# A change to a kernel

A Trainium2 kernel in raw Bass. Each change is traced through the code before it is run; then its result is given, and at the end why.

## The inputs

From the reference program:

~~~python
kernel_name = 'mk_flamingo_gated_d1_seqx_r4_c88f54'
~~~

The reference program's inputs, by name, type and shape:

~~~text
x: float32 [32, 112, 256]
ctx_1024: float32 [32, 375, 256]
g_xattn: float32 [1]
g_ffn: float32 [1]
L0_xattn_Wq: float32 [256, 256]
L0_xattn_bq: float32 [256]
L0_xattn_Wk: float32 [256, 256]
L0_xattn_bk: float32 [256]
L0_xattn_Wv: float32 [256, 256]
L0_xattn_bv: float32 [256]
L0_xattn_Wo: float32 [256, 256]
L0_xattn_bo: float32 [256]
L0_xattn_w1: float32 [64, 3]
L0_xattn_b1: float32 [64]
L0_xattn_w2: float32 [64, 64]
L0_xattn_b2: float32 [64]
L0_xattn_w3: float32 [1, 64]
L0_xattn_b3: float32 [1]
L0_ffn_w_gate: float32 [1024, 256]
L0_ffn_w_up: float32 [1024, 256]
L0_ffn_w_down: float32 [256, 1024]
~~~

## The kernel

This version passes the check below. Parts that the changes do not touch are left out, as marked.

~~~python
import math
from contextlib import ExitStack
import concourse.bass as bass
from concourse import mybir
F32 = mybir.dt.float32
BF16 = mybir.dt.bfloat16
ALU = mybir.AluOpType
ACT = mybir.ActivationFunctionType
AX = mybir.AxisListType
B, SQ, SK, D = 32, 112, 375, 256
H, DK = 16, 16
P = 128
C = D // P
HG = P // DK
KC = 3
KR = P
KEYS = [min(KR, SK - c * KR) for c in range(KC)]
SKP = KC * KR
VW = 32
F = 1024
FC = F // P
DH = 64
LOG_T_MIN, LOG_T_MAX = math.log(0.1), math.log(10.0)
EPS = 1e-5
ROUND = 1.5 * 2.0 ** 23
FLT_MAX = 3.4028234663852886e38
TWO_ONES = 1.0 + 0x3F80 / 2.0 ** 23
PARTS = 3
K_STACK = [0, 1, 2, 0, 1, 0]
STACK = len(K_STACK) * DK
MROW = STACK
SLOTS = 8
RING = 4
KRING = 6
CRING = 6
VRING = 3
SRING = 8
K_AHEAD = 2
Q_AHEAD = 2
V_LAG = 2
BACK = 26
O_LAG = 4
P_LAG = 5
LN_GROUPS = [(0, 1), (1, 4), (4, 10)]
HOMED = 4
LN2 = math.log(2.0)
TILES = B * SQ // P
GROUP = 2
EARLY_TILES = 22
EARLY_GROUPS = EARLY_TILES // GROUP
HRING, XRING, T_LAG, Y_LAG, YRING = 4, 8, 2, 5, 4
ON_DVE = 6
XSC_MIN = 1e-5 * math.sqrt(EPS)
GROUPS = TILES // GROUP
TAIL = SLOTS * B + 2
def gated_block(nc, x_d, ctx_d, cst, out_d):
    qbounce = nc.dram_tensor("qbounce", (KRING, PARTS, DK * H, SQ), BF16).ap()
    x2_d = nc.dram_tensor("x2_dram", (B, SQ, D), F32).ap()
    x2_rows = x2_d.rearrange("b s d -> (b s) d")
    out_rows = out_d.rearrange("b s d -> (b s) d")
    es = ExitStack()
    with es:
        def sb(name, shape, dt=F32):
            return es.enter_context(nc.sbuf_tensor(name, shape, dt))
        def ps(name, shape, dt=F32):
            return es.enter_context(nc.psum_tensor(name, shape, dt))
        def sem(name):
            return es.enter_context(nc.semaphore(name))
# ... lines 69 to 72 left out
        w2t, w3b = sb("w2t_sb", [DH, DH]), sb("w3b_sb", [DH, P])
        b1, b2, b3 = sb("b1_sb", [DH, 1]), sb("b2_sb", [DH, 1]), sb("b3_sb", [P, 1])
        gx, tg, ln2 = sb("gx_sb", [P, 1]), sb("tg_sb", [P, 1]), sb("ln2_sb", [P, 1])
        ident, identb = sb("ident_sb", [P, P]), sb("identb_sb", [P, P], BF16)
# ... lines 77 to 91 left out
        nmp, nmr, nmt = sb("nmp", [SQ, PARTS, H], BF16), sb("nmr", [SQ, H]), sb("nmt", [PARTS * H, SQ], BF16)
# ... lines 93 to 96 left out
        hid1, hid2 = sb("hid1", [DH, 2 * H]), sb("hid2", [DH, 2 * H])
# ... lines 98 to 104 left out
        xt = sb("xt", [P, 2, D])
        LN_REST = LN_GROUPS[-1][1]
        PAIRS = (B - LN_REST) // 2
        x_in_pt = pt[0:SQ, :, :, :].rearrange("s a c q -> s (a c q)")
        passing = [x2[:, :, :], xt[0:SQ, :, :], xm[:, :, :]]
        def x_row(b):
            return x_in_pt[:, b * D:(b + 1) * D]
        FW = D * F // P
# ... lines 113 to 118 left out
        st2, mv2 = sb("st2", [P, TILES, 6]), sb("mv2", [P, TILES, 2])
# ... lines 120 to 129 left out
        def roomy(ring, elements, bf16=False):
            first = room_at[0]
            each = elements // 2 if bf16 else elements
            room_at[0] = first + ring * each
            view = room.ap().bitcast(BF16) if bf16 else room.ap()
            scale = 2 if bf16 else 1
            return [view[:, scale * (first + i * each):scale * (first + (i + 1) * each)] for i in range(ring)]
# ... lines 137 to 139 left out
        def halves(n):
            return [slice(0, F // 2), slice(F // 2, F)] if n == TILES - 1 else [slice(0, F)]
        def need(k):
            return (P * k + P - 1) // SQ
        def xqt(k):
            slot = k % EARLY_TILES
            home, at = (in_kp, slot) if slot < 17 else (in_kf, slot - 17)
            return home[:, at * D:(at + 1) * D].rearrange("p (c r) -> p c r", c=C)
        p_s = [ps(f"p_s{i}", [P, 2, 512]) for i in range(2)]
        p_t = [ps(f"p_t{i}", [P, 512]) for i in range(2)]
        p_o = ps("p_o", [P, 512])
        p_m = ps("p_m", [P, 512])
        RIDE, RIDE_H, RIDE_G = SK, H // 4 * SQ, H // 4 * SQ + 2 * H
        ride = [p_s[i][:, :, RIDE:RIDE + SQ] for i in range(2)]
        o_acc = p_o[:, 0:H // 4 * SQ].rearrange("p (g q) -> p g q", q=SQ)
        t_m = p_o.ap().bitcast(BF16)[0:PARTS * H, 2 * RIDE_H:2 * RIDE_H + SQ]
        t_h1 = p_o[0:DH, RIDE_H:RIDE_H + 2 * H]
        t_h2 = p_o[0:DH, RIDE_G:RIDE_G + 2 * H]
        t_h3 = p_o[:, RIDE_H:RIDE_H + 2 * H]
        OT_AT, XT_AT = 2, 0
        V_AT = {6: (0, V_LAG), 7: (1, V_LAG), 0: (2, V_LAG + 1)}
        V_COPY_AT = {7: (0, V_LAG), 0: (1, V_LAG + 1), 1: (2, V_LAG + 1)}
        last_ride = p_t[1][:, 0:C * SQ].rearrange("p (c q) -> p c q", c=C)
        tail_ride = p_s[0][:, 1, 0:C * SQ].rearrange("p (c q) -> p c q", c=C)
        p_g, p_u = p_s[0], p_s[1]
        p_y = [p_o, p_m]
        def st_home(r, i):
            return p_s[1][:, i, :] if r + BACK >= TAIL and r % 2 == 1 else p_t[i][:, :]
        def ride_of(t, m5):
            return last_ride if m5 == B - 1 else tail_ride if t >= TAIL else ride[t % 2]
        def p_xq(i):
            home = p_s[0].ap().bitcast(BF16).rearrange("p b k -> p (b k)") if i < EARLY_GROUPS else p_t[1].ap().bitcast(BF16)
            return home[:, 0:GROUP * D].rearrange("p (g c r) -> p g c r", g=GROUP, c=C)
# ... lines 173 to 176 left out
        s_pbn, s_pag = sem("s_pairs_bn"), sem("s_pairs_aggr")
# ... lines 178 to 180 left out
        s_x2d = [sem(f"s_x2_in_dram{i}") for i in range(2)]
        s_ctx = [sem(f"s_ctx{i}") for i in range(CRING)]
        s_pre, s_ln, s_lnq = sem("s_setup_dve"), sem("s_ln_dve"), sem("s_ln_sqrt")
# ... lines 184 to 192 left out
        s_mp, s_mpx, s_mt, s_mtc, s_mrow = sem("s_m_split"), sem("s_m_chain"), sem("s_m_transposed"), sem("s_m_copied"), sem("s_m_rows")
        s_feat, s_fx, s_fr = sem("s_feats"), sem("s_feat_chain"), sem("s_feat_recip")
        s_h1, s_g1, s_h2, s_g2, s_h3, s_lt, s_ltx, s_c = (sem(f"s_mlp_{i}") for i in ("h1", "g1", "h2", "g2", "h3", "logt", "clip", "c"))
        s_st, s_e2, s_pv, s_oc = sem("s_scores_t"), sem("s_exp2"), sem("s_pv"), sem("s_o_copied")
# ... lines 197 to 201 left out
        s_xl2 = [sem(f"s_f_stat_tile{i}") for i in range(2)]
        s_bn2, s_ln2, s_sq2 = sem("s_f_bn"), sem("s_f_ln"), sem("s_f_sqrt")
        s_gl = [sem(f"s_f_x_group{i}") for i in range(2)]
        s_ag, s_gx, s_gr, s_gk, s_gq, s_gt, s_gc, s_gs = (sem(f"s_f_x_{i}") for i in ("means", "chain", "rounded", "clipped", "quant", "transposed", "copied", "scales"))
# ... lines 206 to 212 left out
        WEIGHTS = 11
        PRP_ONES, PRP_ROWS, PRP_LN2, PRP_VA = 1, 3, 4, 4 + VRING
        WQ, IDB, TGBO, W1B = 2, 3, 4, 7
        WRAW_AT, ABS_AT, TOT_AT, VA_AT = (6, 0, 3), (13, 7, 10), 14, 19
        SCALE_AT, LEVELS_AT, SCALED = (18, 15, 16), (21, 16, 18), (3, 1, 2)
        PAIR_AT, PAIR_BN, PAIR_AGGR, ROWS_AT = 2, 8, 9, 9
        TN_TOT, TN_SCALE, TN_TGD = 2, 3, 4
        LN_DONE = 4 * len(LN_GROUPS)
        LN_VPE, LN_ALL = LN_DONE + 1, LN_DONE + 2
        LN_AT, LN_SQRT_AT, LN_RSTD_AT = (None, -16, -6), (None, -13, -4), (None, None, -4)
        FIRST_STACK, X2_AT = -10, -8
        REST_VAR, REST_SQRT, REST_RSTD = PAIR_AT + 3 * PAIRS + 5, PAIR_AT + 3 * PAIRS + 6, PAIR_AT + 3 * PAIRS + 8
        def ln_group(x):
            return next(i for i, (first, end) in enumerate(LN_GROUPS) if first <= x < end)
        def pair_at(t, lag):
            j, off = divmod(t - PAIR_AT - lag, 3)
            return j if off == 0 and 0 <= j < PAIRS else None
        def count(per_batch, n, extra=0):
            return per_batch * n + extra
        def ring_count(per_use, n, ring):
            return per_use * (n // ring + 1)
        ORDER = ["V2", "Q", "K0", "OP", "K1", "OB", "V0", "V1"]
        OF = {"Q": Q_AHEAD, "V0": -V_LAG, "V1": -V_LAG, "V2": -V_LAG - 1, "OP": -P_LAG, "K0": K_AHEAD, "K1": K_AHEAD, "OB": -O_LAG}
        FIRST, FIRST_KEYS = 2, {-16: (0, 0), -14: (0, 1), -12: (1, 0), -10: (1, 1)}
        def k_home(f, c):
            return p_t[c] if f < FIRST else p_m
        def active(piece, n):
            return 0 <= n + OF[piece] < B
        def emptied(piece, n):
            b = n + OF[piece]
            return {
                "Q": (s_qc, count(1, b, 1)),
                "V0": (s_vc, count(3, b, 1)), "V1": (s_vc, count(3, b, 2)), "V2": (s_vc, count(3, b, 3)),
                "K0": (s_kc, count(2, b, 1)), "K1": (s_kc, count(2, b, 2)),
                "OB": (s_on, count(1, b, 1)), "OP": (s_x2, count(1, b, 1)),
            }[piece]
        def before(piece, n):
            at = ORDER.index(piece)
            while n >= -K_AHEAD:
                at -= 1
                if at < 0:
                    n, at = n - 1, SLOTS - 1
                if n >= -K_AHEAD and active(ORDER[at], n) and not (ORDER[at] in ("K0", "K1") and n + K_AHEAD < FIRST):
                    return emptied(ORDER[at], n)
            return None
        def pair_of(n):
            return n % 2 == 0 and 2 <= n <= B
        BETWEEN = {SLOTS * (B + 3) + 4: 0, SLOTS * (B + 3) + 6: 1, SLOTS * (B + 3) + 7: 2, SLOTS * (B + 4) + 1: 3, SLOTS * (B + 4) + 3: 4, SLOTS * (B + 4) + 5: 5, SLOTS * (B + 5) + 6: 6}
        X_AT, SQ_AT = TAIL, 7
        VAR_AT, SQRT_AT, RSTD_AT, RSTD_LATE = SLOTS * B + 6, SLOTS * B + 7, SLOTS * (B + 3) + 2, 18
        LATE_AT = {8: EARLY_GROUPS, 11: EARLY_GROUPS + 1, 14: EARLY_GROUPS + 2}
        def group_at(t, lag):
            i, odd = divmod(t - X_AT - lag, 2)
            return i if odd == 0 and 0 <= i < EARLY_GROUPS else None
        def timeline(slot, tile):
            for t in range(-SLOTS * K_AHEAD, SLOTS * (B + P_LAG + 1) + 7):
                slot(t)
                if t in BETWEEN:
                    tile(BETWEEN[t])
            for s in range(len(BETWEEN), TILES + Y_LAG + 3):
                tile(s)
        block = es.enter_context(nc.Block())
        @block.sync
        def _(sp):
            def load_ctx(b):
                sp.dma_start(ctxt[:, b % CRING], ctx_d[b].rearrange("(c p) k -> p c k", p=P)).then_inc(s_ctx[b % CRING], 16)
            def load_xa(b):
                sp.dma_start(xa[:, b % 2, :], x_d[b]).then_inc(s_xa[b % 2], 16)
            def load_w(dst, name, done):
                sp.dma_start(dst[:, :, :], cst[name].rearrange("(c p) o -> p c o", p=P)).then_inc(done, 16)
            def load_x(i):
                first, end = LN_GROUPS[i]
                sp.dma_start(x_in_pt[:, first * D:end * D].rearrange("s (b d) -> s b d", d=D), x_d[first:end].rearrange("b s d -> s b d")).then_inc(s_xs[i], 16)
# ... lines 286 to 292 left out
            def load_pair(j):
                if j >= len(passing):
                    sp.wait_ge(s_pbn, count(1, j - len(passing), 1))
                b = LN_REST + 2 * j
                sp.dma_start(passing[j % len(passing)], x_d[b:b + 2].rearrange("b s d -> s b d")).then_inc(s_xp[j % len(passing)], 16)
            def stack_first():
                for i, part in sorted(enumerate(K_STACK), key=lambda s: s[1]):
                    if i == part:
                        sp.wait_ge(*((s_kx, 1), (s_kx, 3), (s_kp2, 1))[part])
                    if i == 1:
                        bounce_q(0)
                    dst = kst[0][i * DK:(i + 1) * DK].rearrange("d (h c) k -> d h c k", c=C)[:, :, 0, 0:SK]
                    sp.dma_start(dst, kp[:, 0, 0, part, :]).then_inc(s_kst[0], 16)
            def stack_k(f, c):
                sp.wait_ge(s_kp2, count(2, f, c + 1))
                for i, part in enumerate(K_STACK):
                    dst = kst[f % KRING][i * DK:(i + 1) * DK].rearrange("d (h c) k -> d h c k", c=C)[:, :, c, 0:SK]
                    sp.dma_start(dst, kp[:, f % 2, c, part, :]).then_inc(s_kst[f % KRING], 16)
            def bounce_q(f):
                sp.wait_ge(s_qp2, count(1, f, 1))
                sp.dma_start(qbounce[f % KRING].rearrange("r (p c) q -> p r (c q)", c=C),
                             qp[:, f % 2].rearrange("p r c q -> p r (c q)")).then_inc(s_qd, 16)
            def load_group(i):
                if i >= 2:
                    sp.wait_ge(s_gx, count(4, i - 2, 1))
                for g in range(GROUP):
                    k = GROUP * i + g
                    sp.dma_start(xl[:, i % 2, g, :], x2_rows[P * k:P * (k + 1)]).then_inc(s_gl[i % 2], 16)
            def slot(t):
# ... lines 322 to 336 left out
                if p == 5 and 0 <= n - 4 < B:
# ... lines 338 to 340 left out
                    else:
                        sp.wait_ge(s_pbn, PAIRS - 2)
                    sp.dma_start(xm[:, m % 2, :], x_d[m]).then_inc(s_xm[m % 2], 16)
                if p == 5 and 0 <= n - P_LAG < B:
                    m5 = n - P_LAG
                    sp.wait_ge(s_x2, count(1, m5, 1))
                    sp.dma_start(x2_d[m5], x2[:, m5 % 2, :]).then_inc(s_x2d[m5 % 2], 16)
                if t == FIRST_STACK:
                    stack_first()
# ... lines 350 to 368 left out
                if j is not None:
                    load_pair(j)
                if 1 <= t - ROWS_AT + 1 < KRING:
                    if t == ROWS_AT:
                        sp.wait_ge(s_prp, PRP_ROWS)
                    sp.dma_start(kst[t - ROWS_AT + 1][MROW:MROW + PARTS], kst[0][MROW:MROW + PARTS]).then_inc(s_ones, 16)
                b = n - P_LAG - 1
                if p == 6 and 0 <= b < B:
                    sp.wait_ge(s_x2d[b % 2], ring_count(16, b, 2))
                    for k in range(TILES):
                        if need(k) == b:
                            if k >= 2:
                                sp.wait_ge(s_bn2, count(1, k - 2, 1))
                            else:
                                sp.wait_ge(s_pbn, PAIRS)
                            sp.dma_start(xt[:, k % 2, :], x2_rows[P * k:P * (k + 1)]).then_inc(s_xl2[k % 2], 16)
                i = group_at(t, -3)
                if i is not None:
                    if i == 0:
                        sp.wait_ge(s_vmm, count(3, 27, 3))
                    load_group(i)
            def tile(s):
# ... lines 391 to 403 left out
                if 0 <= n < TILES:
                    if n == 0:
                        sp.wait_ge(s_st, 2 * SLOTS * B)
                    if n >= XRING:
                        sp.wait_ge(s_yo, count(1, n - XRING, 1))
                    sp.dma_start(xr[n % XRING], x2_rows[P * n:P * (n + 1)]).then_inc(s_xr[n % XRING], 16)
                if s + 1 in LATE_AT:
                    load_group(LATE_AT[s + 1])
# ... lines 412 to 491 left out
                    def upto(i):
                        pool.wait_ge(s_fx, 9 * (j - 1) + i)
# ... lines 494 to 552 left out
            def quant_group(i):
                pool.wait_ge(s_gr, count(1, i, 1))
                if i == 0:
                    pool.wait_ge(s_qd, 16 * B)
                nc.gpsimd.tensor_scalar(fxn[:, i % 2], fxn[:, i % 2], ROUND + 127.0, ROUND - 128.0, ALU.min, ALU.max).then_inc(s_gk, 1)
                pool.wait_ge(s_gk, count(1, i, 1))
                if i >= 2:
                    pool.wait_ge(s_gt, count(1, i - 2, 1))
                nc.gpsimd.tensor_scalar(fxq[:, i % 2], fxn[:, i % 2], 1.0, -ROUND, ALU.mult, ALU.add).then_inc(s_gq, 1)
# ... lines 562 to 582 left out
        def _(dve):
            steps = [0]
            def chain(ins, done, at):
                steps[0] += 1
                ins.then_inc(done, 1)
                dve.wait_ge(done, at)
            def ln_stats(i):
                first, end = LN_GROUPS[i]
                dve.wait_ge(s_xs[i], 16)
                for b in range(first, end):
                    last = nc.vector.bn_stats(st1[:, b], x_row(b))
                chain(last, s_ln, count(4, i, 1))
                for b in range(first, end):
                    last = nc.vector.bn_aggr(mv[:, b], st1[:, b])
                chain(last, s_ln, count(4, i, 2))
                chain(nc.vector.tensor_scalar(vpe[0:SQ, first:end], mv[:, first:end, 1], EPS, None, ALU.add), s_ln, count(4, i, 3))
            def ln_rstd(i):
                first, end = LN_GROUPS[i]
                dve.wait_ge(s_lnq, i + 1)
                chain(nc.vector.reciprocal(rstd[:, first:end], sdev[0:SQ, first:end]), s_ln, count(4, i, 4))
# ... lines 603 to 608 left out
            def split_first_q():
                lo, mid, hi = (qp[:, 0, i] for i in range(PARTS))
                chain(nc.vector.tensor_copy(hi, qf[:, :, :]), s_qx, 1)
                dve.wait_ge(s_qs, 1)
                chain(nc.vector.tensor_tensor(qf[:, :, :], qf[:, :, :], hi, ALU.subtract), s_qx, 2)
                chain(nc.vector.tensor_copy(mid, qf[:, :, :]), s_qx, 3)
                nc.vector.tensor_tensor(lo, qf[:, :, :], mid, ALU.subtract).then_inc(s_qp2, 1)
            def split_first_k():
                hi, mid, lo = (kp[:, 0, 1, i] for i in range(PARTS))
                dve.wait_ge(s_kc, 2)
                chain(nc.vector.tensor_copy(hi, kf[:, 1]), s_kd, 1)
                chain(nc.vector.tensor_tensor(kf[:, 1], kf[:, 1], hi, ALU.subtract), s_kd, 2)
                chain(nc.vector.tensor_copy(mid, kf[:, 1]), s_kd, 3)
                dve.wait_ge(s_kp2, 1)
                nc.vector.tensor_tensor(lo, kf[:, 1], mid, ALU.subtract).then_inc(s_kp2, 1)
            def setup(t):
                for i in range(1, len(LN_GROUPS)):
                    if t == LN_AT[i]:
                        ln_stats(i)
                    if t == LN_RSTD_AT[i]:
                        ln_rstd(i)
                if t == -14:
                    split_first_q()
                    split_first_k()
                    ln_rstd(1)
                    dve.wait_ge(s_xt, 1)
                    nc.vector.tensor_scalar(xn[:, :], x_row(1), mv[:, 1, 0:1], rstd[:, 1:2], ALU.subtract, ALU.mult).then_inc(s_xn, 1)
                if t == -6:
                    dve.wait_ge(s_k, 16)
                    chain(nc.vector.tensor_copy(identb[:, :], ident[:, :]), s_pre, IDB)
                if t == 13:
                    dve.wait_ge(s_w, 16 * WEIGHTS)
                    dve.wait_ge(s_pra, 1)
                    chain(nc.vector.tensor_scalar(bo[:, :], bo[:, :], tg[:, 0:1], None, ALU.mult), s_pre, TGBO)
                    for j, s in enumerate((1.0 / (SQ * SK), -1.0 / SQ, 1.0 / (SQ * (SK - 1.0) * (SK // 2) ** 2))):
                        chain(nc.vector.tensor_scalar(w1b[:, j], w1b[:, j], s, None, ALU.mult), s_pre, TGBO + 1 + j)
                j = pair_at(t, PAIR_BN - PAIR_AT)
                if j is not None:
                    b = LN_REST + 2 * j
                    dve.wait_ge(s_xp[j % len(passing)], ring_count(16, j, len(passing)))
                    for i in range(2):
                        last = nc.vector.bn_stats(st1[:, b + i], passing[j % len(passing)][:, i, :])
                    last.then_inc(s_pbn, 1)
                j = pair_at(t, PAIR_AGGR - PAIR_AT)
                if j is not None:
                    b = LN_REST + 2 * j
                    dve.wait_ge(s_pbn, count(1, j, 1))
                    for i in range(2):
                        last = nc.vector.bn_aggr(mv[:, b + i], st1[:, b + i])
                    last.then_inc(s_pag, 1)
                if t == REST_VAR:
                    dve.wait_ge(s_pag, PAIRS)
                    nc.vector.tensor_scalar(vpe[0:SQ, LN_REST:B], mv[:, LN_REST:B, 1], EPS, None, ALU.add).then_inc(s_ln, 1)
                if t == REST_RSTD:
                    dve.wait_ge(s_lnq, len(LN_GROUPS) + 1)
                    nc.vector.reciprocal(rstd[:, LN_REST:B], sdev[0:SQ, LN_REST:B]).then_inc(s_ln, 1)
            def slot(t):
                n, p = divmod(t, SLOTS)
                m, m5 = n - O_LAG, n - P_LAG
                def copy_v(b, ch):
                    if ch == 0 and b == 0:
                        dve.wait_ge(s_prp, PRP_VA)
                    if ch == 0 and b >= VRING:
                        dve.wait_ge(s_pv, count(4, b - VRING, 4))
                    dve.wait_ge(s_vmm, count(3, b, ch + 1))
                    nc.vector.tensor_tensor(va[b % VRING][0:KEYS[ch], ch, :, 0:DK], p_m[0:KEYS[ch], 0:D].rearrange("k (h d) -> k h d", d=DK),
                                            bv[0:KEYS[ch], :].rearrange("k (h d) -> k h d", d=DK), ALU.add).then_inc(s_vc, 1)
                if p in V_COPY_AT:
                    ch, lag = V_COPY_AT[p]
                    if 0 <= n - lag < B:
                        copy_v(n - lag, ch)
                if p == 2 and 0 <= n + Q_AHEAD < B:
                    b = n + Q_AHEAD
                    dve.wait_ge(s_qmm, count(1, b, 1))
                    if b > 0:
                        dve.wait_ge(s_qp2, count(1, b))
# ... lines 685 to 688 left out
                if p == 4 and 0 <= m5 < B:
                    dve.wait_ge(s_op, count(1, m5, 1))
                    dve.wait_ge(s_xb, count(1, m5, 1))
                    if m5 >= 2:
                        dve.wait_ge(s_x2d[m5 % 2], ring_count(16, m5 - 2, 2))
                    nc.vector.scalar_tensor_tensor(out=x2[:, m5 % 2, :], in0=p_m[0:SQ, 0:D], scalar=tg[0:SQ, 0:1], in1=xm[:, m5 % 2, :],
                                                   op0=ALU.mult, op1=ALU.add).then_inc(s_x2, 1)
# ... lines 696 to 715 left out
                    dve.wait_ge(s_s, count(SLOTS, n, p + 1))
                if p == OT_AT and 0 <= m5 < B:
                    dve.wait_ge(s_ott, count(1, m5, 1))
                    if m5 > 0:
                        dve.wait_ge(s_op, count(1, m5))
                    nc.vector.tensor_copy(ot[:, :, :], ride_of(t, m5)).then_inc(s_otc, 1)
                if p == XT_AT and 0 <= n + Q_AHEAD < B:
                    x = n + Q_AHEAD
                    dve.wait_ge(s_xt, count(1, x, 1))
                    if x > 0:
                        dve.wait_ge(s_qmm, count(1, x))
                    nc.vector.tensor_copy(xnt[:, :, :], ride[t % 2]).then_inc(s_xtc, 1)
                if 0 <= t < SLOTS * B:
                    nc.vector.tensor_reduce(nm[:, n % RING, 2 * p:2 * p + 2], p_s[t % 2][0:SQ, :, 0:SK], axis=AX.X, op=ALU.max,
                                            negate=True).then_inc(s_max, 1)
                b = n - P_LAG - 2
                if p == 5 and 0 <= b < B:
                    for k in range(TILES):
                        if need(k) == b:
                            dve.wait_ge(s_xl2[k % 2], ring_count(16, k, 2))
                            nc.vector.bn_stats(st2[:, k, :], xt[:, k % 2, :]).then_inc(s_bn2, 1)
                if p == 6 and 0 <= b < B:
                    for k in range(TILES):
                        if need(k) == b:
                            dve.wait_ge(s_bn2, k + 1)
                            nc.vector.bn_aggr(mv2[:, k], st2[:, k]).then_inc(s_ag, 1)
                setup(t)
                if t == TOT_AT:
                    dve.wait_ge(s_tot, 1)
                    nc.vector.tensor_scalar(wtot[:, :], p_t[0][:, 0:3], 1.0 / (D * F), None, ALU.mult).then_inc(s_tn, 1)
                    dve.wait_ge(s_tn, 1)
                    nc.vector.tensor_scalar(wtot[:, :], wtot[:, :], 1e-5, None, ALU.max).then_inc(s_tn, 1)
                    dve.wait_ge(s_tn, TN_TOT)
                    nc.vector.reciprocal(wscale[:, :], wtot[:, :]).then_inc(s_tn, 1)
# ... lines 750 to 761 left out
            def rows_var(first, end, j):
                dve.wait_ge(s_ag, end)
                nc.vector.tensor_scalar(vpe2[:, first:end], mv2[:, first:end, 1], EPS, None, ALU.add).then_inc(s_ln2, 1)
            def rows_scale(first, end, j):
                dve.wait_ge(s_sq2, j + 1)
                nc.vector.reciprocal(rstd2[:, first:end], sdev2[:, first:end]).then_inc(s_ln2, 1)
                dve.wait_ge(s_ln2, count(3, j, 2))
                dve.wait_ge(s_gx, count(4, end // GROUP))
                nc.vector.tensor_tensor(rstd2[:, first:end], rstd2[:, first:end], xsc[:, first:end], ALU.mult).then_inc(s_ln2, 1)
                dve.wait_ge(s_ln2, count(3, j, 3))
                nc.vector.tensor_scalar(gsc[:, first:end], rstd2[:, first:end], wtot[:, 0:1], None, ALU.mult).then_inc(s_gs, 1)
                nc.vector.tensor_scalar(usc[:, first:end], rstd2[:, first:end], wtot[:, 1:2], None, ALU.mult).then_inc(s_gs, 1)
            def x_group(i):
                of = slice(GROUP * i, GROUP * (i + 1))
# ... lines 776 to 791 left out
            def copy_group(i):
                dve.wait_ge(s_gt, count(1, i, 1))
                if i == 0:
                    dve.wait_ge(s_kp2, count(2, B - 1, 2))
                    for b in (B - 2, B - 1):
                        dve.wait_ge(s_kst[b % KRING], ring_count(192, b, KRING))
                for g in range(GROUP):
                    k = GROUP * i + g
                    if k >= EARLY_TILES:
                        dve.wait_ge(s_u, count(1, k - EARLY_TILES, 1))
                    last = nc.vector.tensor_copy(xqt(k), p_xq(i)[:, g])
                last.then_inc(s_gc, 1)
# ... lines 804 to 847 left out
        def _(act):
            def load_w(dst, name, done):
                act.dma_start(dst[:, :, :], cst[name].rearrange("(c p) o -> p c o", p=P)).then_inc(done, 16)
            def load(dst, name, done):
                act.dma_start(dst[:, :], cst[name]).then_inc(done, 16)
            def root(first, end):
                nc.scalar.activation(sdev[0:SQ, first:end], vpe[0:SQ, first:end], ACT.Sqrt).then_inc(s_lnq, 1)
            def stack_first():
                act.wait_ge(s_prp, PRP_ONES + 1)
                for i, part in sorted(enumerate(K_STACK), key=lambda s: s[1]):
                    if i == part:
                        act.wait_ge(*((s_kd, 1), (s_kd, 3), (s_kp2, 2))[part])
                    dst = kst[0][i * DK:(i + 1) * DK].rearrange("d (h c) k -> d h c k", c=C)[:, :, 1, 0:SK]
                    act.dma_start(dst, kp[:, 0, 1, part, :]).then_inc(s_kst[0], 16)
# ... lines 862 to 869 left out
            def slot(t):
# ... lines 871 to 891 left out
                def copy_k():
                    c = (p - 3) // 2
                    if f == 0 and c == 0:
                        act.wait_ge(s_bk, 16)
                    act.wait_ge(s_kmm, count(2, f, c + 1))
                    if f > 0:
                        act.wait_ge(s_kp2, count(2, f - 1, c + 1))
                    nc.scalar.activation(kf[:, c], k_home(f, c)[:, 0:SK], ACT.Identity, bias=bk[:, c:c + 1],
                                         accum_out=sumk[:, f % SRING, c:c + 1]).then_inc(s_kc, 1)
# ... lines 901 to 907 left out
                if p == 7 and pair_of(n):
                    act.wait_ge(s_h2, n // 2)
                    if n > 2:
                        act.wait_ge(s_h3, n // 2 - 1)
                    nc.scalar.activation(hid2[:, :], t_h2, ACT.Gelu, bias=b2[:, 0:1]).then_inc(s_g2, 1)
                if t == REST_SQRT:
                    act.wait_ge(s_ln, LN_VPE)
# ... lines 915 to 918 left out
                if p == 0 and pair_of(n - 1):
                    act.wait_ge(s_h3, (n - 1) // 2)
                    if n > 3:
                        act.wait_ge(s_ltx, (n - 1) // 2 - 1)
                    nc.scalar.activation(lt[:, :], t_h3, ACT.Identity, bias=b3[:, 0:1]).then_inc(s_lt, 1)
                if p == 2 and pair_of(n - 1):
                    if n == 3:
                        act.wait_ge(s_prp, PRP_LN2)
                    act.wait_ge(s_ltx, (n - 1) // 2)
                    r0 = (n - 3) % RING
                    nc.scalar.activation(ct[:, r0:r0 + 2].rearrange("p b h -> p (b h)"), ltc[:, :], ACT.Exp, scale=-1.0, bias=ln2[:, 0:1]).then_inc(s_c, 1)
                if p == 2 and 0 <= n - 1 < B:
                    b = n - 1
                    act.wait_ge(s_mt, count(1, b, 1))
                    if b > 0:
                        act.wait_ge(s_mrow, count(16, b))
                    nc.scalar.copy(nmt[:, :], t_m).then_inc(s_mtc, 1)
                if p == 4 and 0 <= m < B:
                    act.wait_ge(s_pv, count(4, m, 4))
                    if m > 0:
                        act.wait_ge(s_ob, count(1, m))
                    nc.scalar.copy(oa[:, :, :], o_acc).then_inc(s_oc, 1)
                r = t - BACK - 1
                if 0 <= r < SLOTS * B:
# ... lines 943 to 948 left out
                        if h == 0 and nr % 2 == 0:
                            act.wait_ge(s_c, nr // 2 + 1)
                        if r == 0 and i == 0:
                            act.wait_ge(s_fw, 3)
                        nc.scalar.activation(pt[:, (2 * r + i) % 8], st_home(r, i)[:, 0:KC * SQ].rearrange("k (c q) -> k c q", c=KC), ACT.Exp,
                                             scale=ct[:, nr % RING, h:h + 1]).then_inc(s_e2, 1)
                if 0 <= t - 1 < SLOTS * B:
                    ne, pe_ = divmod(t - 1, SLOTS)
                    act.wait_ge(s_max, count(SLOTS, ne, pe_ + 1))
                    if t - 1 >= 2:
                        act.wait_ge(s_bn, count(SLOTS, ne, pe_ - 1))
                    for i in range(2):
                        h = 2 * pe_ + i
# ... lines 962 to 983 left out
            def round_group(i):
                act.wait_ge(s_gx, count(4, i, 4))
                for g in range(GROUP):
                    k = GROUP * i + g
                    last = nc.scalar.activation(fxn[:, i % 2, g], fxn[:, i % 2, g], ACT.Copy, scale=xinv[:, k:k + 1], bias=ROUND)
                last.then_inc(s_gr, 1)
# ... lines 990 to 1021 left out
        def _(pe):
            pe.wait_ge(s_prp, PRP_ONES)
            for _ in range(12):
                nc.tensor.matmul(p_t[0][:, 0:P], ones, ones, start=True, stop=True)
            def take(piece, n):
                free = before(piece, n)
                if free is not None:
                    pe.wait_ge(*free)
            def first_key(f, c):
                if f == 0 and c == 0:
                    pe.wait_ge(s_wk, 16)
                if c == 0:
                    pe.wait_ge(s_ctx[f], 16)
                if f > 0:
                    pe.wait_ge(s_kc, count(2, f - 1, c + 1))
                for k in range(C):
                    last = nc.tensor.matmul(p_t[c][:, 0:SK], wk[:, k, c * P:(c + 1) * P], ctxt[:, f, k, :], start=(k == 0), stop=(k == C - 1))
                last.then_inc(s_kmm, 1)
            def slot(t):
# ... lines 1041 to 1043 left out
                if t >= 2:
                    pe.wait_ge(s_e1, min(t - 1, SLOTS * B))
                if p == OT_AT and 0 <= m5 < B:
                    pe.wait_ge(s_ong, count(1, m5, 1))
                    if m5 == B - 1:
                        pe.wait_ge(s_e2, 2 * SLOTS * B)
                    for c in range(C):
                        last = nc.tensor.transpose(ride_of(t, m5)[:, c, :], ong[:, c * P:(c + 1) * P], ident[0:SQ, 0:SQ])
                    last.then_inc(s_ott, 1)
                if p == XT_AT and 0 <= n + Q_AHEAD < B:
                    x = n + Q_AHEAD
                    if x == 0:
                        pe.wait_ge(s_k, 16)
                    else:
                        pe.wait_ge(s_xtc, count(1, x))
                    pe.wait_ge(s_xn, count(1, x, 1))
                    for c in range(C):
# ... lines 1061 to 1064 left out
                if 0 <= t < SLOTS * B:
                    if p == 0:
                        pe.wait_ge(s_kst[n % KRING], ring_count(192, n, KRING))
                        pe.wait_ge(s_qst[n % KRING], ring_count(48, n, KRING))
                    for i in range(2):
                        h = 2 * p + i
# ... lines 1071 to 1073 left out
                g = r - 2
                def pv():
                    ng, pg = divmod(g, SLOTS)
                    grp = pg // 2
                    pe.wait_ge(s_e2, count(2 * SLOTS, ng, 4 * grp + 4))
                    if grp == 0:
                        pe.wait_ge(s_vc, count(3, ng, 3))
                        if ng > 0:
                            pe.wait_ge(s_oc, count(1, ng))
                    for c in range(KC):
                        for i in range(4):
                            last = mm(o_acc[VW * i:VW * (i + 1), grp, :], va[ng % VRING][0:KEYS[c], c, 4 * grp + i, :], pt[0:KEYS[c], (2 * (g - 1) + i) % 8, c, :],
                                      start=(c == 0), stop=(c == KC - 1))
                    last.then_inc(s_pv, 1)
                def scores_t():
                    nr, pr = divmod(r, SLOTS)
                    if pr == 0:
                        pe.wait_ge(s_mrow, count(16, nr, 16))
                        if nr == 0:
                            pe.wait_ge(s_prp, PRP_ROWS)
                            pe.wait_ge(s_ones, 16 * (KRING - 1))
                            pe.wait_ge(s_tn, 1)
                    for i in range(2):
                        h = 2 * pr + i
                        same = r - 1 if t <= TAIL else r - 2
                        if t == TAIL + 1:
                            pe.wait_ge(s_e1, SLOTS * B)
                        elif r > 0:
                            pe.wait_ge(s_e2, 2 * same + i + 1)
                        for c in range(KC):
                            last = mm(st_home(r, i)[:, c * SQ:(c + 1) * SQ], kst[nr % KRING][:, h, c * KR:(c + 1) * KR], qst[nr % KRING][:, h, :], start=True, stop=True)
                        last.then_inc(s_st, 1)
                weighted = 0 <= g < SLOTS * B and g % 2 == 1
                if 0 <= r < SLOTS * B and t >= TAIL:
                    scores_t()
                if p == 1 and pair_of(n - 1):
                    pe.wait_ge(s_lt, (n - 1) // 2)
                if p == 3 and 0 <= n - 1 < B:
                    pe.wait_ge(s_mtc, count(1, n - 1, 1))
                if weighted and p != 7:
                    pv()
                if p == 1 and 0 <= n - 1 < B:
                    if n == 1:
                        pe.wait_ge(s_pre, IDB)
                    if 0 <= n - O_LAG - 1:
                        pe.wait_ge(s_oc, min(n - O_LAG, B))
                    pe.wait_ge(s_mp, count(1, n - 1, 1))
                    nc.tensor.transpose(t_m, nmp[:, :, :].rearrange("q r h -> q (r h)"), identb[0:SQ, 0:SQ]).then_inc(s_mt, 1)
                if p == 5 and pair_of(n):
                    j = n // 2
                    if j == 1:
                        pe.wait_ge(s_pre, W1B)
                    if 0 <= m:
                        pe.wait_ge(s_oc, min(count(1, m, 1), B))
                    pe.wait_ge(s_mtc, count(1, n - 1, 1))
                    pe.wait_ge(s_feat, 2 * j)
                    pe.wait_ge(s_fx, 9 * j)
                    r0 = (n - 2) % RING
                    mm(t_h1, w1b[:, 0], prodm[:, :, :, :].rearrange("p b h c -> p (b h c)"), start=True, stop=False)
                    mm(t_h1, w1b[0:SQ, 1], nm[:, r0:r0 + 2].rearrange("q b h -> q (b h)"), start=False, stop=False)
                    mm(t_h1, w1b[0:SQ, 2], fd[:, :], start=False, stop=True).then_inc(s_h1, 1)
                if p == 7 and pair_of(n):
                    pe.wait_ge(s_g1, n // 2)
                    mm(t_h2, w2t[:, :], hid1[:, :], start=True, stop=True).then_inc(s_h2, 1)
                if p == 1 and active("Q", n):
                    take("Q", n)
                    if n + Q_AHEAD == 0:
                        pe.wait_ge(s_pre, WQ)
                    pe.wait_ge(s_xtc, count(1, n + Q_AHEAD, 1))
                    for c in range(C):
                        for k in range(C):
                            last = mm(p_m[:, c * SQ:(c + 1) * SQ], wq[:, k, c * P:(c + 1) * P], xnt[:, k, :], start=(k == 0), stop=(k == C - 1))
                    last.then_inc(s_qmm, 1)
                if p in V_AT and active(f"V{V_AT[p][0]}", n):
                    ch, lag = V_AT[p]
                    v = n - lag
                    take(f"V{ch}", n)
                    if v == 0 and ch == 0:
                        pe.wait_ge(s_w, 16 * WEIGHTS)
                    for k in range(C):
                        last = mm(p_m[0:KEYS[ch], 0:D], ctxt[:, v % CRING, k, ch * KR:ch * KR + KEYS[ch]], wv[:, k, :], start=(k == 0), stop=(k == C - 1))
                    last.then_inc(s_vmm, 1)
                if p == 3 and active("OP", n):
                    take("OP", n)
                    pe.wait_ge(s_otc, count(1, m5, 1))
                    for k in range(C):
                        last = mm(p_m[0:SQ, 0:D], ot[:, k, :], wo[:, k, :], start=(k == 0), stop=(k == C - 1))
                    last.then_inc(s_op, 1)
                if t in FIRST_KEYS and p != XT_AT:
                    first_key(*FIRST_KEYS[t])
                if p in (2, 4) and f >= FIRST and active("K0", n):
                    c = (p - 2) // 2
                    take(f"K{c}", n)
                    if c == 0:
                        pe.wait_ge(s_ctx[f % CRING], ring_count(16, f, CRING))
                    for k in range(C):
                        last = mm(p_m[:, 0:SK], wk[:, k, c * P:(c + 1) * P], ctxt[:, f % CRING, k, :], start=(k == 0), stop=(k == C - 1))
                    last.then_inc(s_kmm, 1)
                if p == 5 and active("OB", n):
                    take("OB", n)
                    pe.wait_ge(s_oc, count(1, m, 1))
                    for g4 in range(H // 4):
                        last = nc.tensor.transpose(p_m[0:SQ, g4 * P:(g4 + 1) * P], oa[:, g4, :], ident[:, :])
                    last.then_inc(s_ob, 1)
                if weighted and p == 7:
                    if pair_of(n):
                        pe.wait_ge(s_g2, n // 2)
                    pv()
                if 0 <= r < SLOTS * B and t < TAIL:
                    scores_t()
                if p == 7 and pair_of(n):
                    pe.wait_ge(s_g2, n // 2)
                    mm(t_h3, w3b[:, :], hid2[:, :], start=True, stop=True).then_inc(s_h3, 1)
                if t == TOT_AT:
                    pe.wait_ge(s_abs, 3)
                    pe.wait_ge(s_prp, PRP_ONES)
                    mm(p_t[0][:, 0:3], ones, wsum[:, :], start=True, stop=True).then_inc(s_tot, 1)
                i = group_at(t, 3)
                if i is not None:
# ... lines 1193 to 1195 left out
            def transpose_group(i):
                pe.wait_ge(s_gq, count(1, i, 1))
                if i > 0:
                    pe.wait_ge(s_gc, count(1, i))
                for g in range(GROUP):
                    for c in range(C):
                        last = nc.tensor.transpose(p_xq(i)[:, g, c, :], fxq[:, i % 2, g, c * P:(c + 1) * P], identb[:, :])
                last.then_inc(s_gt, 1)
            def product(dst, wm, n):
                for hf in range(2):
                    for k in range(C):
                        last = nc.tensor.matmul(dst[:, hf, :], xqt(n)[:, k, :], wq8[wm][:, k * F + hf * 512:k * F + (hf + 1) * 512],
                                                start=(k == 0), stop=(k == C - 1))
                return last
# ... lines 1210 to 1244 left out
def kernel(x, ctx_1024, g_xattn, g_ffn, L0_xattn_Wq, L0_xattn_bq, L0_xattn_Wk, L0_xattn_bk, L0_xattn_Wv, L0_xattn_bv,
# ... lines 1246 to 1250 left out
    def rows(a, n=P):
        a = np.asarray(a).reshape(-1)
        return np.broadcast_to(a, (n, a.size))
    def by_tile(w):
        w = np.asarray(w)
        return w.reshape(HG, C, DK, -1).transpose(1, 2, 0, 3).reshape(D, -1)
    arrays = {
# ... lines 1258 to 1267 left out
        "ident": np.eye(P, dtype=np.float32), "hmask": np.tile(np.eye(HG, dtype=np.float32), (DK, 1)),
# ... lines 1269 to 1271 left out
    aps = {k[:-5]: nc.dram_tensor(k, a.shape, mybir.dt.from_np(a.dtype), kind="ExternalInput").ap() for k, a in arrays.items()}
    out = nc.dram_tensor("out_dram", (B, SQ, D), F32, kind="ExternalOutput").ap()
# ... lines 1274 to 1276 left out
~~~

## The check

Each version is built for the chip and then run in the instruction-level simulator with its race detector on. The run must end, and the outputs must be finite and agree with the reference within bounds. A version can fail by a data race, a semaphore race, a deadlock, NaN or inf, wrong values, a read of memory that it has not written, or a refusal by the build. The simulator fills memory that was never written with NaN and refuses most reads of bytes that still belong to an earlier tile.

## Change 1, to the kernel above

~~~diff
--- before.py
+++ after.py
@@ -156,7 +156,7 @@
         t_h1 = p_o[0:DH, RIDE_H:RIDE_H + 2 * H]
         t_h2 = p_o[0:DH, RIDE_G:RIDE_G + 2 * H]
         t_h3 = p_o[:, RIDE_H:RIDE_H + 2 * H]
-        OT_AT, XT_AT = 2, 0
+        OT_AT = 2
         V_AT = {6: (0, V_LAG), 7: (1, V_LAG), 0: (2, V_LAG + 1)}
         V_COPY_AT = {7: (0, V_LAG), 0: (1, V_LAG + 1), 1: (2, V_LAG + 1)}
         last_ride = p_t[1][:, 0:C * SQ].rearrange("p (c q) -> p c q", c=C)
@@ -257,10 +257,19 @@
             return None
         def pair_of(n):
             return n % 2 == 0 and 2 <= n <= B
+        def turned(t):
+            n, p = divmod(t, SLOTS)
+            x = n + 1 + Q_AHEAD if p == 7 and pair_of(n) else n + Q_AHEAD if p == 0 and not pair_of(n - 1) else B
+            return x if 0 <= x < B else None
         BETWEEN = {SLOTS * (B + 3) + 4: 0, SLOTS * (B + 3) + 6: 1, SLOTS * (B + 3) + 7: 2, SLOTS * (B + 4) + 1: 3, SLOTS * (B + 4) + 3: 4, SLOTS * (B + 4) + 5: 5, SLOTS * (B + 5) + 6: 6}
         X_AT, SQ_AT = TAIL, 7
         VAR_AT, SQRT_AT, RSTD_AT, RSTD_LATE = SLOTS * B + 6, SLOTS * B + 7, SLOTS * (B + 3) + 2, 18
         LATE_AT = {8: EARLY_GROUPS, 11: EARLY_GROUPS + 1, 14: EARLY_GROUPS + 2}
+        def stat_slot(b):
+            n = b + P_LAG + 2
+            return SLOTS * n + 5 if n > B - 2 else SLOTS * (n + n % 2) + 7
+        def stat_load_slot(b):
+            return SLOTS * (b + P_LAG + 1) + 6 if b + P_LAG + 2 > B - 2 else SLOTS * (b + P_LAG + 2)
         def group_at(t, lag):
             i, odd = divmod(t - X_AT - lag, 2)
             return i if odd == 0 and 0 <= i < EARLY_GROUPS else None
@@ -372,16 +381,14 @@
                     if t == ROWS_AT:
                         sp.wait_ge(s_prp, PRP_ROWS)
                     sp.dma_start(kst[t - ROWS_AT + 1][MROW:MROW + PARTS], kst[0][MROW:MROW + PARTS]).then_inc(s_ones, 16)
-                b = n - P_LAG - 1
-                if p == 6 and 0 <= b < B:
-                    sp.wait_ge(s_x2d[b % 2], ring_count(16, b, 2))
-                    for k in range(TILES):
-                        if need(k) == b:
-                            if k >= 2:
-                                sp.wait_ge(s_bn2, count(1, k - 2, 1))
-                            else:
-                                sp.wait_ge(s_pbn, PAIRS)
-                            sp.dma_start(xt[:, k % 2, :], x2_rows[P * k:P * (k + 1)]).then_inc(s_xl2[k % 2], 16)
+                for k in range(TILES):
+                    if t == stat_load_slot(need(k)):
+                        sp.wait_ge(s_x2d[need(k) % 2], ring_count(16, need(k), 2))
+                        if k >= 2:
+                            sp.wait_ge(s_bn2, count(1, k - 2, 1))
+                        else:
+                            sp.wait_ge(s_pbn, PAIRS)
+                        sp.dma_start(xt[:, k % 2, :], x2_rows[P * k:P * (k + 1)]).then_inc(s_xl2[k % 2], 16)
                 i = group_at(t, -3)
                 if i is not None:
                     if i == 0:
@@ -675,7 +682,10 @@
                                             bv[0:KEYS[ch], :].rearrange("k (h d) -> k h d", d=DK), ALU.add).then_inc(s_vc, 1)
                 if p in V_COPY_AT:
                     ch, lag = V_COPY_AT[p]
-                    if 0 <= n - lag < B:
+                    early = p in (0, 1) and pair_of(n - 1)
+                    if early and p == 0 and 0 <= n - lag < B:
+                        copy_v(n - lag, 2)
+                    elif not early and 0 <= n - lag < B:
                         copy_v(n - lag, ch)
                 if p == 2 and 0 <= n + Q_AHEAD < B:
                     b = n + Q_AHEAD
@@ -719,8 +729,8 @@
                     if m5 > 0:
                         dve.wait_ge(s_op, count(1, m5))
                     nc.vector.tensor_copy(ot[:, :, :], ride_of(t, m5)).then_inc(s_otc, 1)
-                if p == XT_AT and 0 <= n + Q_AHEAD < B:
-                    x = n + Q_AHEAD
+                x = turned(t)
+                if x is not None:
                     dve.wait_ge(s_xt, count(1, x, 1))
                     if x > 0:
                         dve.wait_ge(s_qmm, count(1, x))
@@ -728,17 +738,15 @@
                 if 0 <= t < SLOTS * B:
                     nc.vector.tensor_reduce(nm[:, n % RING, 2 * p:2 * p + 2], p_s[t % 2][0:SQ, :, 0:SK], axis=AX.X, op=ALU.max,
                                             negate=True).then_inc(s_max, 1)
-                b = n - P_LAG - 2
-                if p == 5 and 0 <= b < B:
-                    for k in range(TILES):
-                        if need(k) == b:
-                            dve.wait_ge(s_xl2[k % 2], ring_count(16, k, 2))
-                            nc.vector.bn_stats(st2[:, k, :], xt[:, k % 2, :]).then_inc(s_bn2, 1)
-                if p == 6 and 0 <= b < B:
-                    for k in range(TILES):
-                        if need(k) == b:
-                            dve.wait_ge(s_bn2, k + 1)
-                            nc.vector.bn_aggr(mv2[:, k], st2[:, k]).then_inc(s_ag, 1)
+                now = [k for k in range(TILES) if t == stat_slot(need(k))]
+                for k in now:
+                    dve.wait_ge(s_xl2[k % 2], ring_count(16, k, 2))
+                    nc.vector.bn_stats(st2[:, k, :], xt[:, k % 2, :]).then_inc(s_bn2, 1)
+                if p == 7 and pair_of(n) and 0 <= n - V_LAG < B:
+                    copy_v(n - V_LAG, 1)
+                for k in now:
+                    dve.wait_ge(s_bn2, k + 1)
+                    nc.vector.bn_aggr(mv2[:, k], st2[:, k]).then_inc(s_ag, 1)
                 setup(t)
                 if t == TOT_AT:
                     dve.wait_ge(s_tot, 1)
@@ -1050,8 +1058,8 @@
                     for c in range(C):
                         last = nc.tensor.transpose(ride_of(t, m5)[:, c, :], ong[:, c * P:(c + 1) * P], ident[0:SQ, 0:SQ])
                     last.then_inc(s_ott, 1)
-                if p == XT_AT and 0 <= n + Q_AHEAD < B:
-                    x = n + Q_AHEAD
+                x = turned(t)
+                if x is not None:
                     if x == 0:
                         pe.wait_ge(s_k, 16)
                     else:
@@ -1110,7 +1118,7 @@
                     pe.wait_ge(s_lt, (n - 1) // 2)
                 if p == 3 and 0 <= n - 1 < B:
                     pe.wait_ge(s_mtc, count(1, n - 1, 1))
-                if weighted and p != 7:
+                if weighted and p in (3, 5):
                     pv()
                 if p == 1 and 0 <= n - 1 < B:
                     if n == 1:
@@ -1144,22 +1152,24 @@
                         for k in range(C):
                             last = mm(p_m[:, c * SQ:(c + 1) * SQ], wq[:, k, c * P:(c + 1) * P], xnt[:, k, :], start=(k == 0), stop=(k == C - 1))
                     last.then_inc(s_qmm, 1)
-                if p in V_AT and active(f"V{V_AT[p][0]}", n):
-                    ch, lag = V_AT[p]
-                    v = n - lag
-                    take(f"V{ch}", n)
+                if weighted and p == 1:
+                    pv()
+                def value(ch, v, row):
+                    take(f"V{ch}", row)
                     if v == 0 and ch == 0:
                         pe.wait_ge(s_w, 16 * WEIGHTS)
                     for k in range(C):
                         last = mm(p_m[0:KEYS[ch], 0:D], ctxt[:, v % CRING, k, ch * KR:ch * KR + KEYS[ch]], wv[:, k, :], start=(k == 0), stop=(k == C - 1))
                     last.then_inc(s_vmm, 1)
+                if p in V_AT and active(f"V{V_AT[p][0]}", n) and not (p == 0 and pair_of(n - 1)):
+                    value(V_AT[p][0], n - V_AT[p][1], n)
                 if p == 3 and active("OP", n):
                     take("OP", n)
                     pe.wait_ge(s_otc, count(1, m5, 1))
                     for k in range(C):
                         last = mm(p_m[0:SQ, 0:D], ot[:, k, :], wo[:, k, :], start=(k == 0), stop=(k == C - 1))
                     last.then_inc(s_op, 1)
-                if t in FIRST_KEYS and p != XT_AT:
+                if t in FIRST_KEYS and p != 0:
                     first_key(*FIRST_KEYS[t])
                 if p in (2, 4) and f >= FIRST and active("K0", n):
                     c = (p - 2) // 2
@@ -1179,11 +1189,13 @@
                     if pair_of(n):
                         pe.wait_ge(s_g2, n // 2)
                     pv()
+                if p == 7 and pair_of(n):
+                    if active("V2", n + 1):
+                        value(2, n + 1 - V_AT[0][1], n + 1)
+                    pe.wait_ge(s_g2, n // 2)
+                    mm(t_h3, w3b[:, :], hid2[:, :], start=True, stop=True).then_inc(s_h3, 1)
                 if 0 <= r < SLOTS * B and t < TAIL:
                     scores_t()
-                if p == 7 and pair_of(n):
-                    pe.wait_ge(s_g2, n // 2)
-                    mm(t_h3, w3b[:, :], hid2[:, :], start=True, stop=True).then_inc(s_h3, 1)
                 if t == TOT_AT:
                     pe.wait_ge(s_abs, 3)
                     pe.wait_ge(s_prp, PRP_ONES)
~~~

### Trace

1. The hunks in order.
- `XT_AT` is removed.
- `turned(t)` is new: the xn transpose for odd x from 5 up moves from p=0 of odd n to p=7 of the even n before it; it touches `ride`, `s_xt`, `s_xtc`, `s_xn`.
- `stat_slot` and `stat_load_slot` are new.
- SP: the `xt` loads move; `s_x2d`, `s_bn2`, `s_pbn`, `s_xl2`.
- DVE: the V copies move; `va`, `p_m`, `s_vc`, `s_vmm`.
- DVE: the `xnt` copy follows `turned`.
- DVE: `bn_stats` and `bn_aggr` share one slot, with a new `copy_v(n - V_LAG, 1)` between them.
- PE: the transpose follows `turned`.
- PE: `pv()` at p=1 moves behind the Q projection; `p_o`, `t_m`.
- PE: `value()` is factored out; V2 is skipped at p=0 after a pair row.
- PE: `first_key` tests `p != 0`, the old value.
- PE: V2 and `t_h3` are issued at p=7 before `scores_t()`.

2. The V copy condition: `early = p in (0, 1) and pair_of(n - 1)`, with `V_COPY_AT = {7: (0, 2), 0: (1, 3), 1: (2, 3)}`. `pair_of(n)` holds for n = 2, 4, ..., 32.
- n=2, p=7: `early` is false, so `copy_v(0, 0)` raises `s_vc` to 1. Later in the slot the new line issues `copy_v(0, 1)`, giving 2.
- n=3, p=0: `early` holds, `copy_v(0, 2)` gives 3. At p=1 neither branch fires.
- n=3, p=7: `copy_v(1, 0)` gives 4. n=4: p=0 and p=1 are not early, so (1,1) and (1,2) give 5 and 6.
- n=32, p=7: (30,0), (30,1); n=33: (30,2), then (31,0); n=34: `pair_of(33)` is false, (31,1), (31,2).
Each (b, ch) is copied once, in the order that `count(3, b, ch + 1)` expects.

3. PE value matmuls and the hand-over of `p_m`. At n=2: V0(0) at p=6, V1(0) at p=7, then `value(2, n + 1 - 3, n + 1)` = `value(2, 0, 3)`. `take("V2", 3)` calls `before`, which steps to `ORDER[7]` = V1 at n=2 and waits `s_vc >= count(3, 0, 2)` = 2. That is the new copy, which waits `s_vmm >= 2`, raised by V1 earlier in the same PE slot. Q at n=3 waits on `emptied("V2", 3)` = `s_vc >= 3`, met at DVE n=3, p=0. At n=32 `active("V2", 33)` gives b=30. The `s_vmm` order stays V0, V1, V2, and `p_m` is guarded throughout.

4. Does PE's new wait in slot t=23 form a cycle? DVE reaches `copy_v(0, 1)` after the `xnt` copy (`s_xt`, start of PE's slot), the reduce (`s_s`, scores early in PE's slot) and any `bn_stats`. All of these precede V2 on PE. ACT's `hid2` gelu waits `s_h2`, raised before V2. No cycle appears here.

5. `turned(t)`: t=-16 gives x=0, t=-8 gives 1, t=0 gives 2, t=8 gives 3 (`pair_of(0)` is false), t=16 gives 4, t=23 gives 5, t=24 gives None, t=32 gives 6. The last: n=28, p=7 gives 31; n=30 gives 32 and 33, both None. Each x appears once, in order. At t=23 the target is `ride[1]`, in `p_s[1]`; `pe.wait_ge(s_e1, min(t - 1, ...))` = 22 frees it, as for every slot. DVE's `dve.wait_ge(s_s, count(SLOTS, n, p + 1))` precedes the copy, so this slot's score matmuls into those banks are finished. ACT reads those banks only after `s_max`, which follows the copy on DVE. The write into `xnt` waits `s_qmm >= 5`, met by Q(4) at n=2, p=1.

6. `pe.wait_ge(s_xn, count(1, x, 1))` now comes at t=23 for x=5, one slot earlier. The producer of `xn` for x >= 2 is in lines left out, so this point stays open. If it sits on a Pool slot whose waits need PE work from slot 23, PE would hang; the printed lines show no such wait.

7. The statistic slots. `need(k) = (128k + 127) // 112` gives 1, 2, 3, 4, 5, 6, 7, 9, 10, ..., 15, 17, ..., 23, 25, ..., 31. With n = b + 7:
- b=1: n=8, stats at t=71; load at 64.
- b=2: n=9, rounded to 10, t=87; load at 72.
- b=3: n=10, t=87; load at 80.
- b=4 and b=5: t=103; loads at 88 and 96.
- b=22, 23 (k=19, 20): n=29, 30, t=247.
- b=25 (k=21): n=32 > 30, stats at 261, load at 8·31+6 = 254, as before.
At most two consecutive k share a slot, so `xt[:, k % 2]` differs. The k order rises, so `s_bn2` and `s_ag` still count k+1.

8. Can the load of tile k wait on statistics that lie behind a DVE wait on SP? k=2 (t=80) waits `s_bn2 >= 1`, from t=71. k=3 (t=88) waits 2, from t=87. k=4 (t=96) waits 3, from t=87. At the gap: k=6 (b=7, n=14) stats 119; k=7 (b=9, n=16) load 128, stats 135; k=8 (b=10) load 136 waits k=6; k=9 (b=11) load 144 waits k=7. k=21 at 254 waits k=19 at 247; k=22 (b=26) at 262 waits k=20. Every producer is in an earlier slot than the load, and every load is earlier than its consumer.

9. DRAM order for `x2_rows`. Tile k spans batches up to `need(k)`. SP waits `s_x2d[b % 2] >= ring_count(16, b, 2)`. The store of b is issued at n=b+5, p=5, the load at n=b+7, p=0; the next same-parity store (b+2) comes at n=b+7, p=5, after the wait in SP's program, so no other increment fills the count. Batch b-1 uses the other semaphore. The old code waited for every b, including 0, 8, 16, 24; those waits are gone. Tile k=0 covers rows 0 to 127, batches 0 and 1, and waits only `s_x2d[1] >= 16` directly. Tile k=7 covers rows 896 to 1023, batches 8 and 9.

10. Is the store of batch b-1 ordered by another path? At n=b+6, p=5, SP runs `sp.wait_ge(s_x2, count(1, m5, 1))` with m5 = b+1. That increment comes from the DVE `scalar_tensor_tensor` for m5, which follows `dve.wait_ge(s_x2d[m5 % 2], ring_count(16, m5 - 2, 2))`, the completion of store b-1. For k=0: m5=2 at t=61 implies store 0 landed, before the load at t=64. For b=9: m5=10 at t=125, load at 128, store 8 landed.

11. The late branch does not get that delay. k=21: b=25, rows 2688 to 2815; 2688 = 24·112, so it reads batches 24 and 25. The load is at t=254, n=31, p=6, which is n=b+6. SP at t=253 handles m5 = 31-5 = 26 and waits `s_x2 >= 27`; DVE for m5=26 waited `s_x2d[0]` for batch 24. The store of 24 is therefore complete too. At that wait `s_x2d[1]` has only store 25 as its last increment, since store 27 comes at n=32. For k=27 (b=31) the tile before already waited on batch 30.

12. `pv()` at p=1 now follows the `t_m` transpose in bank `p_o`. There g = t-28, so pg = 5 and grp = 2; each group opens with `start=(c == 0)` in its own quadrant and closes within the call, so the transpose clearing bits before it is harmless. ACT's read of `t_m` waits `s_mt`, which now fires before `pv()` writes. ACT `nc.scalar.copy(nmt, t_m)` at its p=2 reads `p_o` partitions 0 to 47 after `act.wait_ge(s_mt, b+1)`. PE after the transpose waits only on the Q guards, then in `pv()` on `s_e2 >= count(16, ng, 12)`. With g = 8ng+5, increment 12 comes from r = g, issued in ACT slot t' = r+27 = t-1, before the copy. `pe.wait_ge(s_mtc, ...)` comes only at p=3. `take("Q")` waits on `s_vc` from DVE, `s_xtc` likewise. So the `pv()` writes to `p_o` (all four quadrants) and ACT's read of the same bank are unordered. First case: g=5, t=33, n=4, b=3. The Trainium skill, "PSUM — Partial Sum Buffer", states that two engines on one bank and quadrant collide even at different addresses. ACT's own waits at its p=2 before the copy (`s_mrow`, `s_ltx` on odd n) do not involve `s_pv`.

13. Moving `t_h3` ahead of `scores_t()` keeps it behind `s_g2` and `pv()`; `lt` still waits `s_h3`.

14. Weighing: counts, slots and DRAM order close. The unordered pair is `pv()` at p=1 against the ACT read of `t_m` in bank `p_o`, from t=33. It depends on bank-level tracking, as the columns are disjoint. The forecast is a PSUM bank conflict.

Verdict before the run: it fails with a data race (chance of passing: 30 in 100).

### Result

The version failed with a data race.

~~~text
PsumBankConflict: PSUM bank conflict (core 0): PE WRITE(p_o) and the earlier Activation READ(p_o) both use PSUM bank 6, partitions 0-31, and nothing orders them: the earlier instruction is Activation instruction #134 and engine PE is only synchronized with Activation instructions through #129.
Prior Instruction I-6910 : ACT TensorCopy wait:S[s_m_rows]>=48 out=[dt.bfloat16@nmt_set:[[112, 48], [1, 112]]] in=[dt.bfloat16@p_o_set+896:[[1024, 48], [1, 112]]]  update:S[s_m_copied]++1
Current Instruction I-10160 :  PE Matmult wait:S[s_exp2]>=12 out=[dt.float32@p_o_set+224:[[512, 32], [1, 112]]] in=[dt.float32@pt_set:[[2688, 128], [1, 112]], dt.float32@va_set+256:[[4608, 128], [1, 32]]] start_tensor_calc=True stop_tensor_calc=False tile_size=(128, 32) tile_position=(0, 0) 
  Fil
~~~

## Trying a fix

Step 12 found this fault: the message's PE Matmult with `wait:S[s_exp2]>=12` is `pv()` at p=1, g=5, t=33, and the Activation read waiting `s_m_rows>=48` is the `nmt` copy for b=3. Its placement behind the `t_m` transpose is the faulty line, so that call alone goes back.

~~~diff
--- before.py
+++ after.py
@@ -1119,5 +1119,5 @@
                 if p == 3 and 0 <= n - 1 < B:
                     pe.wait_ge(s_mtc, count(1, n - 1, 1))
-                if weighted and p in (3, 5):
+                if weighted and p in (1, 3, 5):
                     pv()
                 if p == 1 and 0 <= n - 1 < B:
@@ -1153,6 +1153,4 @@
                             last = mm(p_m[:, c * SQ:(c + 1) * SQ], wq[:, k, c * P:(c + 1) * P], xnt[:, k, :], start=(k == 0), stop=(k == C - 1))
                     last.then_inc(s_qmm, 1)
-                if weighted and p == 1:
-                    pv()
                 def value(ch, v, row):
                     take(f"V{ch}", row)
~~~

At p=1 `pv()` again precedes the transpose that raises `s_mt`, so the ACT copy cannot start before those writes finish, and `s_mtc` guards the next `pv()` at p=3. No wait is added. The V2, `t_h3`, `turned` and statistics moves stay. A second fault among them may have been hidden, chiefly the `s_xn` wait at t=23, whose producer is left out. Chance of passing: 83 in 100.

The patched version passed the check.

The run confirms that the earlier call order clears the conflict and that no second fault shows under this check; the patched version was not run on a chip. The patch cures the fault with no added wait. It gives up one part of the change, `pv()` behind the Q projection at p=1. Keeping that place would take an ordering against the ACT copy, such as a wait on `s_mtc` before the call. Because parts of ACT's slot are left out, the printed lines do not show that such a wait closes no cycle. The other hunks passed together; none was tested alone.

## Why change 1 failed

The rule comes from the Trainium skill, "PSUM — Partial Sum Buffer": two engines on one bank and quadrant must be ordered, even at disjoint columns.

Before the change, `pv()` at p=1 came ahead of the transpose. Matmuls complete in order, so `s_mt` covered its writes, and `pe.wait_ge(s_mtc, ...)` guarded the `pv()` of p=3.

A chip is harmed when the two accesses overlap: the skill page gives status 1004 and mostly wrong data for the reader.

The trace in hindsight. The forecast before the first run was right, and step 12 decided it. The value g = t-28 rested on PE's left-out definition of `r`; the message's output offset (224, group 2) and semaphore count (12) fit g = 5, and its `s_m_rows>=48` fits the copy for b=3 at n=4. Step 5 rested partly on the left-out condition of the `s_s` wait and on left-out ACT reads. The message settles step 14's doubt: disjoint columns of one bank do conflict. The patched version keeps `turned` and the statistic slots, so the hang left open in step 6 does not occur there in the simulator.

To carry over. When a PE write into a PSUM bank is moved past another PE instruction that raises a semaphore, check which ACT or DVE access, read or write, of that bank and quadrant the semaphore releases. As long as the two share that bank and quadrant, the write then has to stay ahead of that instruction, or the write and that access have to be ordered, one after the other's completion, by some wait, direct or through another engine, even at disjoint columns.
